# Zero-operand filler matmuls across the tensor engine's stream, with a constant tile and a semaphore to feed them

A Trainium2 kernel in raw Bass, reviewed for correctness before it was run.

## The reference

~~~python
import numpy as np
import jax
import jax.numpy as jnp
def _softmax(x, axis=-1):
    return jax.nn.softmax(x, axis=axis)
def _gelu(x):
    return jax.nn.gelu(x, approximate=True)
def _silu(x):
    return jax.nn.silu(x)
def _sigmoid(x):
    return jax.nn.sigmoid(x)
def _layernorm(x, axis=-1, eps=1e-05):
    m = jnp.mean(x, axis=axis, keepdims=True)
    v = jnp.var(x, axis=axis, keepdims=True)
    return (x - m) / jnp.sqrt(v + eps)
def _scatter_add(tgt, idx, src, axis=0):
    return tgt.at[idx].add(src)
def _segment_sum(src, seg, n):
    return jax.ops.segment_sum(src, seg, n)
kernel_name = 'mk_conv_attn_hybrid_d2_conv_nchw256_r4_1123e7'
def setup_inputs(seed: int=0):
    np.random.seed(seed)
    _w = jnp.asarray
    def _rec_inputs():
        import jax
        import jax.numpy as jnp
        _gk = jax.random.key(seed)
        x = -0.0002928 + 1 * jax.random.normal(jax.random.fold_in(_gk, 1), (4, 64, 16, 16), jnp.float32)
        return x
    x = _rec_inputs()
    def _L0_conv_setup():
        import jax, jax.numpy as jnp
        import numpy as np
        HEADS = 4
        HEAD_DIM = 32
        DIM = 64
        EPS = 1e-12
        key = jax.random.key(seed)
        ks = jax.random.split(key, 5)
        inner = HEADS * HEAD_DIM
        x = jax.random.normal(ks[0], (4, DIM, 16, 16), dtype=jnp.float32)
        g = jax.random.normal(ks[1], (DIM,), dtype=jnp.float32) * 0.02 + 1.0
        w_qkv = jax.random.normal(ks[2], (3 * inner, DIM), dtype=jnp.float32) * DIM ** (-0.5)
        w_out = jax.random.normal(ks[3], (DIM, inner), dtype=jnp.float32) * inner ** (-0.5)
        b_out = jax.random.normal(ks[4], (DIM,), dtype=jnp.float32) * 0.01
        return {'x': x, 'g': g, 'w_qkv': w_qkv, 'w_out': w_out, 'b_out': b_out}
    _L0_conv_all = _L0_conv_setup()
    _L0_conv_in = {k: v for k, v in _L0_conv_all.items() if k in ('g', 'w_qkv', 'w_out', 'b_out')}
    del _L0_conv_all
    def _L1_attn_setup():
        import jax, jax.numpy as jnp
        import numpy as np
        EMBD = 64
        HEAD = 4
        HEAD_DIM = EMBD // HEAD
        key = jax.random.key(seed)
        ks = jax.random.split(key, 5)
        B, S = (16, 256)
        scale = 1.0 / np.sqrt(EMBD)
        return {'x': jax.random.normal(ks[0], (B, S, EMBD), dtype=jnp.float32), 'W_qkv': jax.random.normal(ks[1], (EMBD, 3 * EMBD), dtype=jnp.float32) * scale, 'b_qkv': jax.random.normal(ks[2], (3 * EMBD,), dtype=jnp.float32) * 0.01, 'W_out': jax.random.normal(ks[3], (EMBD, EMBD), dtype=jnp.float32) * scale, 'b_out': jax.random.normal(ks[4], (EMBD,), dtype=jnp.float32) * 0.01}
    _L1_attn_all = _L1_attn_setup()
    _L1_attn_in = {k: v for k, v in _L1_attn_all.items() if k in ('W_qkv', 'b_qkv', 'W_out', 'b_out')}
    del _L1_attn_all
    def _L1_ffn_setup():
        import jax, jax.numpy as jnp
        import numpy as np
        TOP_K = 2
        key = jax.random.key(seed)
        ks = jax.random.split(key, 4)
        B, L, D, H, E = (8, 1024, 64, 256, 8)
        s = 0.02
        return {'x': jax.random.normal(ks[0], (B, L, D), jnp.float32), 'Wg': jax.random.normal(ks[1], (D, E), jnp.float32) * s, 'bg': jnp.zeros((E,), jnp.float32), 'W1': jax.random.normal(ks[2], (E, D, H), jnp.float32) * s, 'b1': jnp.zeros((E, H), jnp.float32), 'W2': jax.random.normal(ks[3], (E, H, D), jnp.float32) * s, 'b2': jnp.zeros((E, D), jnp.float32)}
    _L1_ffn_all = _L1_ffn_setup()
    _L1_ffn_in = {k: v for k, v in _L1_ffn_all.items() if k in ('Wg', 'bg', 'W1', 'b1', 'W2', 'b2')}
    del _L1_ffn_all
    return {'x': x, 'L0_conv_g': _L0_conv_in['g'], 'L0_conv_w_qkv': _L0_conv_in['w_qkv'], 'L0_conv_w_out': _L0_conv_in['w_out'], 'L0_conv_b_out': _L0_conv_in['b_out'], 'L1_attn_W_qkv': _L1_attn_in['W_qkv'], 'L1_attn_b_qkv': _L1_attn_in['b_qkv'], 'L1_attn_W_out': _L1_attn_in['W_out'], 'L1_attn_b_out': _L1_attn_in['b_out'], 'L1_ffn_Wg': _L1_ffn_in['Wg'], 'L1_ffn_bg': _L1_ffn_in['bg'], 'L1_ffn_W1': _L1_ffn_in['W1'], 'L1_ffn_b1': _L1_ffn_in['b1'], 'L1_ffn_W2': _L1_ffn_in['W2'], 'L1_ffn_b2': _L1_ffn_in['b2']}
def reference(x, L0_conv_g, L0_conv_w_qkv, L0_conv_w_out, L0_conv_b_out, L1_attn_W_qkv, L1_attn_b_qkv, L1_attn_W_out, L1_attn_b_out, L1_ffn_Wg, L1_ffn_bg, L1_ffn_W1, L1_ffn_b1, L1_ffn_W2, L1_ffn_b2):
    import jax
    import jax.numpy as jnp
    def _L0_conv_ref(x, g, w_qkv, w_out, b_out):
        import jax, jax.numpy as jnp
        import numpy as np
        HEADS = 4
        HEAD_DIM = 32
        DIM = 64
        EPS = 1e-12
        b, c, h, w = x.shape
        n = h * w
        xn = x * jax.lax.rsqrt(jnp.mean(x * x, axis=1, keepdims=True) + EPS) * g[None, :, None, None]
        qkv = jnp.einsum('bchw,oc->bohw', xn, w_qkv)
        q, k, v = jnp.split(qkv, 3, axis=1)
        def to_bhnd(t):
            return t.reshape(b, HEADS, HEAD_DIM, n).transpose(0, 1, 3, 2)
        q, k, v = (to_bhnd(q), to_bhnd(k), to_bhnd(v))
        scale = HEAD_DIM ** (-0.5)
        sim = jnp.einsum('bhid,bhjd->bhij', q, k) * scale
        attn = jax.nn.softmax(sim, axis=-1)
        out = jnp.einsum('bhij,bhjd->bhid', attn, v)
        out = out.transpose(0, 1, 3, 2).reshape(b, HEADS * HEAD_DIM, h, w)
        return jnp.einsum('bchw,oc->bohw', out, w_out) + b_out[None, :, None, None]
    def _L1_attn_ref(x, W_qkv, b_qkv, W_out, b_out):
        import jax, jax.numpy as jnp
        import numpy as np
        EMBD = 64
        HEAD = 4
        HEAD_DIM = EMBD // HEAD
        B, S, E = x.shape
        qkv = x @ W_qkv + b_qkv
        q, k, v = jnp.split(qkv, 3, axis=-1)
        q = q.reshape(B, S, HEAD, HEAD_DIM).transpose(0, 2, 1, 3)
        k = k.reshape(B, S, HEAD, HEAD_DIM).transpose(0, 2, 1, 3)
        v = v.reshape(B, S, HEAD, HEAD_DIM).transpose(0, 2, 1, 3)
        att = jnp.einsum('bhqd,bhkd->bhqk', q, k) / jnp.sqrt(jnp.float32(HEAD_DIM))
        causal = jnp.tril(jnp.ones((S, S), dtype=bool))
        att = jnp.where(causal, att, -jnp.inf)
        att = jax.nn.softmax(att, axis=-1)
        out = jnp.einsum('bhqk,bhkd->bhqd', att, v)
        out = out.transpose(0, 2, 1, 3).reshape(B, S, E)
        return out @ W_out + b_out
    def _L1_ffn_ref(x, Wg, bg, W1, b1, W2, b2):
        import jax, jax.numpy as jnp
        import numpy as np
        TOP_K = 2
        B, L, D = x.shape
        E = W1.shape[0]
        xf = x.reshape(-1, D)
        gate_logits = xf @ Wg + bg
        top_w, top_i = jax.lax.top_k(gate_logits, TOP_K)
        top_w = jax.nn.softmax(top_w, axis=-1)
        w_dense = jnp.sum(jax.nn.one_hot(top_i, E, dtype=xf.dtype) * top_w[..., None], axis=1)
        out = jnp.zeros_like(xf)
        for e in range(E):
            h = jax.nn.gelu(xf @ W1[e] + b1[e], approximate=False)
            out = out + w_dense[:, e:e + 1] * (h @ W2[e] + b2[e])
        return out.reshape(B, L, D)
    def _gn(v, G=32, eps=1e-05):
        B_, C_, H_, W_ = v.shape
        g = v.reshape(B_, G, C_ // G, H_, W_)
        m = jnp.mean(g, axis=(2, 3, 4), keepdims=True)
        s = jnp.var(g, axis=(2, 3, 4), keepdims=True)
        return ((g - m) / jnp.sqrt(s + eps)).reshape(v.shape)
    def _ln_c(v, eps=1e-06):
        m = jnp.mean(v, axis=1, keepdims=True)
        s = jnp.var(v, axis=1, keepdims=True)
        return (v - m) / jnp.sqrt(s + eps)
    def _ln_t(v, eps=1e-05):
        m = jnp.mean(v, axis=-1, keepdims=True)
        s = jnp.var(v, axis=-1, keepdims=True)
        return (v - m) / jnp.sqrt(s + eps)
    def _to_tokens(v):
        B_, C_, H_, W_ = v.shape
        return v.reshape(B_, C_, H_ * W_).transpose(0, 2, 1)
    def _from_tokens(t, like):
        B_, C_, H_, W_ = like.shape
        return t.transpose(0, 2, 1).reshape(B_, C_, H_, W_)
    x = x + _L0_conv_ref(_gn(x), L0_conv_g, L0_conv_w_qkv, L0_conv_w_out, L0_conv_b_out)
    t = _to_tokens(x)
    t = t + _L1_attn_ref(_ln_t(t), L1_attn_W_qkv, L1_attn_b_qkv, L1_attn_W_out, L1_attn_b_out)
    t = t + _L1_ffn_ref(_ln_t(t), L1_ffn_Wg, L1_ffn_bg, L1_ffn_W1, L1_ffn_b1, L1_ffn_W2, L1_ffn_b2)
    x = _from_tokens(t, x)
    return x
_drawn_inputs = setup_inputs
def setup_inputs(seed=0):
    import zlib
    import numpy as np
    out = dict(_drawn_inputs(seed))
    spreads = {'L1_ffn_bg': (0.0, 0.413), 'L1_ffn_b1': (0.0, 2.0), 'L1_ffn_b2': (0.0, 0.628)}
    factors = {'L0_conv_g': 5.889,
     'L0_conv_b_out': 32.844,
     'L1_attn_b_qkv': 29.685,
     'L1_attn_b_out': 32.614,
     'L1_ffn_W1': 14.0,
     'L1_ffn_Wg': 2.725}
    for name, (base, spread) in spreads.items():
        noise = np.random.default_rng([zlib.crc32(name.encode()), seed]).standard_normal(out[name].shape)
        drawn = base * np.exp(spread * noise) if base else spread * noise
        out[name] = jnp.asarray(drawn.astype(out[name].dtype))
    for name, factor in factors.items():
        out[name] = (out[name] * factor).astype(out[name].dtype)
    return out
~~~

## The kernel before

This version passed the check below.

~~~python
from contextlib import ExitStack
import concourse.bass as bass
from concourse import mybir
F32 = mybir.dt.float32
F32R = mybir.dt.float32r
BF16 = mybir.dt.bfloat16
U32 = mybir.dt.uint32
ALU = mybir.AluOpType
ACT = mybir.ActivationFunctionType
AX = mybir.AxisListType
P = 128
MASKED = -1e30
STEPS = (("center", 0, 0), ("scale", 0, 1), ("newton", 0, 4), ("project", 0, 6), ("maxima", 0, 9),
         ("probs", 0, 15), ("values", 0, 20), ("residual", 0, 25),
         ("center", 1, 27), ("scale", 1, 29), ("newton", 1, 32), ("project", 1, 34), ("maxima", 1, 37),
         ("probs", 1, 43), ("values", 1, 48), ("residual", 1, 53),
         ("center", 2, 55), ("scale", 2, 57), ("newton", 2, 60), ("gate", 2, 62))
SKEW = 10
def schedule(images):
    order = sorted((at + SKEW * b, b, i) for i, (_, _, at) in enumerate(STEPS) for b in range(images))
    return [(STEPS[i][0], STEPS[i][1], b) for _, b, i in order]
def hybrid_block(nc, x, g0, wqkv0, wout0, bout0, wqkv1, bqkv1, wout1, bout1, wg, bg, w1, b1, w2, b2, out):
    B, C, HH, WW = x.shape
    T = HH * WW
    H = 4
    D0 = wqkv0.shape[0] // 3 // H
    D1 = wqkv1.shape[1] // 3 // H
    E, _, F = w1.shape
    KT = T // P
    FT = F // P
    NK = E * FT
    TT = B * T // P
    HALF = B * T // 2
    assert (B, C, T, H, D0, D1, E, F) == (4, 64, 256, 4, 32, 16, 8, 256)
    SCALE = (float(D0) ** -0.5, float(D1) ** -0.5)
    EPS = (1e-12, 1e-5, 1e-5)
    GN_EPS = 1e-5
    L1 = T + P
    ORDER = schedule(B)
    SPREAD_AT = [max(e + 3, FT * e) for e in range(E)]
    seat, nth, follows = {}, {}, {}
    holder, kinds = [None] * 8, {}
    def take(key, first, n=1):
        kind = key[0]
        seat[key] = first
        nth[key] = kinds.get(kind, 0)
        kinds[kind] = nth[key] + 1
        follows[key] = sorted({k for k in holder[first:first + n] if k is not None}, key=str)
        for i in range(first, first + n):
            holder[i] = key
    take(("prep_g",), 0)
    take(("prep_t",), 2, 2)
    until = [0] * 8
    def place(key, i, last, n=1):
        first = min((f for f in range(0, 9 - n, n)), key=lambda f: max(until[f:f + n]))
        assert max(until[first:first + n]) <= i, key
        until[first:first + n] = [last + 1] * n
        take(key, first, n)
    for i, (step, l, b) in enumerate(ORDER):
        if step == "center":
            place(("norm", l, b), i, ORDER.index(("newton", l, b)))
        elif step == "project":
            place(("yq", l, b), i, i)
            place(("yk", l, b), i, i)
        elif step == "maxima":
            place(("s", l, b, 0), i, i, 2)
            place(("s", l, b, 1), i, i, 2)
        elif step == "probs":
            place(("t", l, b, 0), i, i, 2)
            place(("t", l, b, 1), i, i, 2)
        elif step == "values":
            place(("pv", l, b), i, i)
        elif step == "residual":
            place(("o", l, b), i, i)
        elif step == "gate":
            place(("logits", l, b), i, i)
        if (step, l, b) == ("values", 1, 0):
            place(("shift",), i, ORDER.index(("residual", 1, 0)))
    for k in range(NK):
        take(("h", k), 2 * (k % 2), 2)
    take(("gate_t",), 7)
    for e in range(E):
        take(("y", e), 4 + e % 2)
        take(("w", e), 6 + e % 2)
    with ExitStack() as ctx:
        def sb(name, shape, dt=F32):
            return ctx.enter_context(nc.sbuf_tensor(name, shape, dt))
        sems = {}
        def sem(name):
            if name not in sems:
                sems[name] = ctx.enter_context(nc.semaphore(name))
            return sems[name]
        bank = ctx.enter_context(nc.psum_tensor("bank", [P, 8, 512], F32))
        def ps(key, lo=0, hi=512, p0=0, p1=P, i=0):
            return bank[p0:p1, seat[key] + i, lo:hi]
        def two(key, lo=0, hi=512):
            return bank[:, seat[key]:seat[key] + 2, lo:hi]
        def full(key):
            return sem("full_" + key[0])
        def free(key):
            return sem("free_" + key[0])
        def claim(pe, key):
            for k in follows[key]:
                pe.wait_ge(free(k), nth[k] + 1)
        def filled(eng, key):
            eng.wait_ge(full(key), nth[key] + 1)
        def emptied(eng, key):
            eng.wait_ge(free(key), nth[key] + 1)
        X = sb("x", [P, B, T])
        dev = sb("dev", [P, B, T])
        sq = sb("sq", [P, B, T])
        rs2 = sb("rs2", [P, B, T])
        xr = sb("xr", [P, B, T])
        XN = sb("xn", [P, B, T])
        Q = sb("q", [P, B, L1])
        K = sb("k", [P, B, L1])
        V1 = sb("v1", [P, B, KT, H, 32])
        mx = sb("mx", [P, B, H, KT])
        diag = sb("diag", [P, B, H, KT, P], F32R)
        pr = sb("pr", [P, B, H, KT * T])
        rden = sb("rden", [P, B, T])
        dr = sb("dr", [P, B, T])
        att = sb("att", [P, B, T])
        ident = sb("ident", [P, P])
        identb = sb("identb", [P, P], BF16)
        cmask = sb("cmask", [P, 2, P], BF16)
        onesf = sb("onesf", [P, 32])
        onesr = sb("onesr", [P, P], F32R)
        avg = sb("avg", [P, P])
        centering = sb("centering", [P, P])
        pairs = sb("pairs", [P, P])
        eps = sb("eps", [P, 3])
        iota = sb("iota", [P, E])
        sel = sb("sel", [2 * E, E, 2, C], F32R)
        st6 = sb("st6", [P, B, 6])
        mv = sb("mv", [P, B, 2])
        gt = sb("gt", [P, 6, B])
        grow = sb("grow", [P, C])
        wq0 = sb("wq0", [P, 3, C])
        wg0 = sb("wg0", [P, 3, 2, C])
        w0t = sb("w0t", [P, 3, P])
        wo0 = sb("wo0", [P, P])
        wo0t = sb("wo0t", [P, P])
        bcol = sb("bcol", [P, 2])
        w_raw = sb("w_raw", [P, 3 * C])
        wgate = sb("wgate", [P, E])
        w_qk = sb("w_qk", [P, 2, H, 32])
        bqkv = sb("bqkv", [P, 3])
        wo1t = sb("wo1t", [P, 2, C])
        w1_sb = sb("w1_sb", [P, E, F])
        w2_sb = sb("w2_sb", [P, NK, C])
        b1_raw = sb("b1_raw", [NK, P])
        b2_raw = sb("b2_raw", [E, 2, C])
        b1c = sb("b1c", [P, NK])
        b2c = sb("b2c", [P, E])
        bgate = sb("bgate", [P, E])
        lg = sb("lg", [P, TT, E])
        m8 = sb("m8", [P, TT, 8])
        i8 = sb("i8", [P, TT, 8], U32)
        i2 = sb("i2", [P, 2, TT])
        df = sb("df", [P, TT])
        th = sb("th", [P, TT])
        wt = sb("wt", [P, 2, TT])
        eq = sb("eq", [P, 2, TT, E])
        wd = sb("wd", [P, TT // 2, 2, E])
        wT = sb("wT", [2 * E, 2, HALF], F32R)
        hid = sb("hid", [P, 3, 2, HALF])
        wc = sb("wc", [P, 2, HALF])
        yw = sb("yw", [P, 2, HALF])
        acc = sb("acc", [P, HALF])
        ld = {n: sem("ld_" + n) for n in ("x", "a", "g", "b", "c", "w1", "w2")}
        stored = sem("stored")
        consts = sem("consts")
        cst = sem("cst")
        stats = sem("stats")
        gact = sem("gact")
        prep_v = sem("prep_v")
        prep_g = sem("prep_g")
        prep_a = sem("prep_a")
        S = {(n, l): sem(f"{n}{l}") for l in range(3) for n in ("dev", "sq", "lnv", "r0", "rs2", "xr", "t2", "xn")}
        S |= {(n, l): sem(f"{n}{l}") for l in range(2) for n in ("diag", "lden", "rden", "dr", "a", "att")}
        gsteps = sem("gsteps")
        tanh = sem("tanh")
        wt_hi = sem("wt_hi")
        hused = sem("hused")
        summed = sem("summed")
        result = sem("result")
        block = ctx.enter_context(nc.Block())
        def f32(ap):
            return ap.bitcast(F32)
        xo = x.rearrange("b c h w -> c b (h w)")
        oo = out.rearrange("b c h w -> c b (h w)")
        @block.sync
        def _(sp):
            sp.dma_start(X[0:C, :, :], xo).then_inc(ld["x"], 16)
            sp.dma_start(wo0[0:C, :], wout0).then_inc(ld["g"], 16)
            sp.dma_start(wo0[C:P, :], wout0).then_inc(ld["g"], 16)
            sp.dma_start(b1_raw[:, :], b1.rearrange("e (j p) -> (e j) p", p=P)).then_inc(ld["g"], 16)
            for r in range(2):
                sp.dma_start(b2_raw[:, r, :], b2).then_inc(ld["g"], 16)
            for p0 in (0, C):
                sp.dma_start(w_raw[p0:p0 + C, :], wqkv1).then_inc(ld["c"], 16)
            for l, b_ in ((0, bout0), (1, bout1)):
                for p0 in (0, C):
                    sp.dma_start(bcol[p0:p0 + C, l:l + 1], b_.rearrange("(c o) -> c o", o=1)).then_inc(ld["b"], 16)
            sp.wait_ge(consts, 3)
            sp.dma_start(wgate[0:C, :], wg).then_inc(ld["c"], 16)
            sp.dma_start(bgate[:, :], bg.partition_broadcast(P)).then_inc(ld["c"], 16)
            bh = bqkv1.rearrange("(s h d o) -> h s d o", s=3, h=H, o=1)
            for h in range(H):
                for s in range(3):
                    sp.dma_start(bqkv[32 * h:32 * h + D1, s:s + 1], bh[h, s]).then_inc(ld["b"], 16)
            for h in range(H):
                for r in range(2):
                    sp.dma_start(wo1t[32 * h:32 * h + D1, r, :], wout1[D1 * h:D1 * h + D1, :]).then_inc(ld["b"], 16)
            for p0 in (0, C):
                sp.dma_start(w1_sb[p0:p0 + C, :, :], w1.rearrange("e c f -> c e f")).then_inc(ld["w1"], 16)
            sp.dma_start(w2_sb[:, :, :], w2.rearrange("e (j p) c -> p (e j) c", p=P)).then_inc(ld["w2"], 16)
            sp.wait_ge(result, 1)
            sp.dma_start(oo[:, 0:2, :], acc[0:C, :].rearrange("p (b t) -> p b t", b=2)).then_inc(stored, 16)
            sp.wait_ge(stored, 32)
        LD_B = 16 * (4 + 3 * H + 2 * H)
        @block.gpsimd
        def _(pool):
            nc.gpsimd.memset(wgate[:, :], 0.0).then_inc(consts, 1)
            nc.gpsimd.memset(bqkv[:, :], 0.0).then_inc(consts, 1)
            nc.gpsimd.memset(wo1t[:, :, :], 0.0).then_inc(consts, 1)
            nc.gpsimd.memset(ident[:, :], 0.0).then_inc(consts, 1)
            nc.gpsimd.memset(pairs[:, :], 0.5).then_inc(consts, 1)
            nc.gpsimd.memset(cmask[:, :, :], 0.0).then_inc(consts, 1)
            pool.wait_ge(consts, 6)
            nc.gpsimd.affine_select(out=ident[:, :], in_=ident[:, :], compare_op=ALU.not_equal, fill=1.0,
                                    base=0, pattern=[[-1, P]], channel_multiplier=1).then_inc(consts, 1)
            pv = pairs[:, :].rearrange("p (g r) -> p g r", r=2)
            nc.gpsimd.affine_select(out=pv, in_=pv, compare_op=ALU.is_ge, fill=0.0, base=0,
                                    pattern=[[-2, C], [0, 2]], channel_multiplier=1).then_inc(consts, 1)
            nc.gpsimd.affine_select(out=cmask[:, 0, :], in_=cmask[:, 0, :], compare_op=ALU.is_ge, fill=MASKED,
                                    base=0, pattern=[[-1, P]], channel_multiplier=1).then_inc(consts, 1)
            nc.gpsimd.affine_select(out=cmask[:, 1, :], in_=cmask[:, 1, :], compare_op=ALU.is_ge, fill=MASKED,
                                    base=0, pattern=[[1, P]], channel_multiplier=-1).then_inc(consts, 1)
            pool.wait_ge(consts, 8)
            nc.gpsimd.affine_select(out=pv, in_=pv, compare_op=ALU.is_ge, fill=0.0, base=1,
                                    pattern=[[2, C], [0, 2]], channel_multiplier=-1).then_inc(consts, 1)
            nc.gpsimd.iota(iota[:, :], pattern=[[1, E]], base=0, channel_multiplier=0,
                           allow_small_or_imprecise_dtypes=True).then_inc(consts, 1)
            nc.gpsimd.memset(w_qk[:, :, :, :], 0.0).then_inc(consts, 1)
            nc.gpsimd.memset(V1[:, :, :, :, :], 0.0).then_inc(consts, 1)
            def pad_qk():
                pool.wait_ge(ld["c"], 16 * 4)
                pool.wait_ge(consts, 13)
                nc.gpsimd.tensor_copy(w_qk[:, :, :, 0:D1],
                                      w_raw[:, 0:2 * C].rearrange("p (s h d) -> p s h d", s=2, h=H)).then_inc(prep_g, 1)
            def scale(l, b):
                pool.wait_ge(S["r0", l], b + 1)
                nc.gpsimd.tensor_tensor(xr[:, b, :], dev[:, b, :], sq[:, b, :], ALU.mult).then_inc(S["xr", l], 1)
            def maxima(l, b):
                for p in range(2):
                    emptied(pool, ("s", l, b, p))
                    for h in (2 * p, 2 * p + 1):
                        for q in range(KT):
                            nc.gpsimd.tensor_scalar(diag[:, b, h, q, :], ident[:, :], mx[:, b, h, q:q + 1], -1.0,
                                                    ALU.mult, ALU.mult).then_inc(S["diag", l], 1)
            for step, l, b in ORDER:
                if step == "scale" and l == 0:
                    scale(l, b)
                if step == "maxima":
                    maxima(l, b)
                    if (l, b) == (0, 0):
                        pad_qk()
            for e in range(E):
                emptied(pool, ("y", e))
                if e == 0:
                    nc.gpsimd.tensor_tensor(acc[0:C, :], yw[0:C, 0, :], X[0:C, 0:2, :].rearrange("p b t -> p (b t)"), ALU.add).then_inc(summed, 1)
                    pool.wait_ge(summed, 1)
                    nc.gpsimd.tensor_tensor(acc[C:P, :], yw[C:P, 0, :], X[C:P, 2:4, :].rearrange("p b t -> p (b t)"), ALU.add).then_inc(summed, 1)
                elif e < E - 1:
                    pool.wait_ge(summed, e + 1)
                    nc.gpsimd.tensor_tensor(acc[:, :], acc[:, :], yw[:, e % 2, :], ALU.add).then_inc(summed, 1)
        @block.scalar
        def _(act):
            act.dma_start(X[C:P, :, :], xo).then_inc(ld["x"], 16)
            act.dma_start(wq0[:, :, :], wqkv0.rearrange("(t p) c -> p t c", p=P)).then_inc(ld["a"], 16)
            act.dma_start(grow[:, :], g0.partition_broadcast(P)).then_inc(ld["a"], 16)
            nc.scalar.preload_act_table_set("natural_log_exp_and_others")
            act.wait_ge(stats, 4)
            nc.scalar.activation(gt[:, 3, :], gt[:, 2, :], ACT.Ln).then_inc(gact, 1)
            act.wait_ge(gact, 1)
            nc.scalar.activation(gt[:, 3, :], gt[:, 3, :], ACT.Exp, scale=-0.5).then_inc(gact, 1)
            def prep_transposed():
                filled(act, ("prep_t",))
                nc.scalar.activation(w0t[:, :, :], ps(("prep_t",), 0, 3 * P).rearrange("p (t o) -> p t o", t=3),
                                     ACT.Copy, scale=-0.5).then_inc(prep_a, 1)
                nc.scalar.activation(wo0t[:, :], ps(("prep_t",), 0, P, i=1), ACT.Copy).then_inc(prep_a, 1)
                nc.scalar.activation(b1c[:, :], ps(("prep_t",), P, P + NK, i=1), ACT.Copy).then_inc(prep_a, 1)
                nc.scalar.activation(b2c[:, :], ps(("prep_t",), 2 * P, 2 * P + E, i=1), ACT.Copy).then_inc(free(("prep_t",)), 1)
            def center(l, b):
                act.wait_ge(S["dev", l], b + 1)
                centred = ps(("norm", l, b), 0, T) if l else dev[:, b, :]
                nc.scalar.activation(sq[:, b, :], centred, ACT.Square).then_inc(S["sq", l], 1)
            def scale(l, b):
                key = ("norm", l, b)
                filled(act, key)
                nc.scalar.activation(sq[:, b, :], ps(key, T, 2 * T), ACT.Ln, bias=eps[:, l:l + 1]).then_inc(S["lnv", l], 1)
                act.wait_ge(S["lnv", l], b + 1)
                nc.scalar.activation(sq[:, b, :], sq[:, b, :], ACT.Exp, scale=-0.5).then_inc(S["r0", l], 1)
                act.wait_ge(S["r0", l], b + 1)
                nc.scalar.activation(rs2[:, b, :], sq[:, b, :], ACT.Square).then_inc(S["rs2", l], 1)
            def project(l, b):
                key = ("yq", l, b)
                filled(act, key)
                if l == 0:
                    nc.scalar.activation(Q[:, b, :], ps(key, 0, L1), ACT.Copy).then_inc(free(key), 1)
                else:
                    act.wait_ge(consts, 14)
                    nc.scalar.activation(V1[:, b, 0, :, 0:D1], ps(key, T, T + C).rearrange("p (h d) -> p h d", h=H), ACT.Copy)
                    if b == 0:
                        act.wait_ge(ld["b"], LD_B)
                    nc.scalar.activation(Q[:, b, 0:T], ps(key, 0, T), ACT.Identity, bias=bqkv[:, 0:1]).then_inc(free(key), 1)
            def probs(l, b):
                n = (512, L1)[l]
                for p in range(2):
                    key = ("t", l, b, p)
                    filled(act, key)
                    nc.scalar.activation(pr[:, b, 2 * p:2 * p + 2, 0:n], two(key, 0, n), ACT.Exp,
                                         scale=SCALE[l]).then_inc(free(key), 1)
            def values(l, b):
                key = ("pv", l, b)
                filled(act, key)
                nc.scalar.activation(rden[:, b, :], ps(key, T, 2 * T), ACT.Ln).then_inc(S["lden", l], 1)
                act.wait_ge(S["lden", l], b + 1)
                nc.scalar.activation(rden[:, b, :], rden[:, b, :], ACT.Exp, scale=-1.0).then_inc(S["rden", l], 1)
            run = {"center": center, "scale": scale, "project": project, "probs": probs, "values": values}
            for step, l, b in ORDER:
                if step in run:
                    run[step](l, b)
                if (step, l, b) == ("center", 0, 0):
                    prep_transposed()
            def gelus(k):
                filled(act, ("h", k))
                if k >= 3:
                    e, j = divmod(k - 3, FT)
                    if j == FT - 1:
                        filled(act, ("y", e))
                    else:
                        act.wait_ge(hused, e + 1)
                nc.scalar.activation(hid[:, k % 3, :, :], two(("h", k)), ACT.Gelu,
                                     bias=b1c[:, k:k + 1]).then_inc(free(("h", k)), 1)
            def spread_out(k):
                for e in range(E):
                    if SPREAD_AT[e] == k:
                        key = ("w", e)
                        filled(act, key)
                        if e >= 2:
                            emptied(act, ("y", e - 2))
                        nc.scalar.activation(wc[:, e % 2, :], ps(key), ACT.Copy).then_inc(free(key), 1)
            for k in range(NK):
                gelus(k)
                if k == 0:
                    act.wait_ge(gsteps, 3)
                    nc.scalar.activation(th[:, :], df[:, :], ACT.Tanh, scale=0.5).then_inc(tanh, 1)
                spread_out(k)
                if k == 2:
                    filled(act, ("gate_t",))
                    nc.scalar.activation(wT[:, 0, :], ps(("gate_t",), p1=2 * E), ACT.Copy).then_inc(wt_hi, 1)
            act.wait_ge(result, 1)
            act.dma_start(oo[:, 2:4, :], acc[C:P, :].rearrange("p (b t) -> p b t", b=2)).then_inc(stored, 16)
            act.wait_ge(stored, 32)
        @block.vector
        def _(dve):
            nc.vector.memset(onesf[:, :], 1.0)
            nc.vector.memset(avg[:, :], 1.0 / P)
            nc.vector.memset(centering[:, :], 1.0)
            for l in range(3):
                i = nc.vector.memset(eps[:, l:l + 1], EPS[l])
            i.then_inc(cst, 1)
            dve.wait_ge(cst, 1)
            nc.vector.tensor_copy(onesr[:, :], centering[:, :]).then_inc(cst, 1)
            dve.wait_ge(consts, 7)
            nc.vector.tensor_copy(identb[:, :], ident[:, :]).then_inc(cst, 1)
            dve.wait_ge(cst, 2)
            nc.vector.tensor_tensor(centering[:, :], ident[:, :], avg[:, :], ALU.subtract).then_inc(cst, 1)
            dve.wait_ge(ld["x"], 32)
            for b in range(B):
                i = nc.vector.bn_stats(st6[:, b, :], X[:, b, :])
            i.then_inc(stats, 1)
            dve.wait_ge(stats, 1)
            for b in range(B):
                i = nc.vector.bn_aggr(mv[:, b, :], st6[:, b, :])
            i.then_inc(stats, 1)
            dve.wait_ge(ld["a"], 32)
            for t in range(3):
                for r in range(2):
                    i = nc.vector.tensor_tensor(wg0[:, t, r, :], wq0[:, t, :], grow[:, :], ALU.mult)
            i.then_inc(prep_v, 1)
            filled(dve, ("prep_g",))
            gmv = ps(("prep_g",), 0, 2 * B).rearrange("p (b s) -> p b s", s=2)
            nc.vector.tensor_tensor(gt[:, 0, :], mv[:, :, 0], gmv[:, :, 0], ALU.subtract).then_inc(stats, 1)
            dve.wait_ge(stats, 3)
            link = sem("group_chain")
            nc.vector.tensor_tensor(gt[:, 1, :], gt[:, 0, :], gt[:, 0, :], ALU.mult).then_inc(link, 1)
            dve.wait_ge(link, 1)
            nc.vector.scalar_tensor_tensor(gt[:, 2, :], gt[:, 1, :], GN_EPS, gmv[:, :, 1], ALU.add, ALU.add).then_inc(stats, 1)
            dve.wait_ge(gact, 2)
            nc.vector.tensor_tensor(gt[:, 4, :], gt[:, 3, :], gt[:, 3, :], ALU.mult).then_inc(link, 1)
            dve.wait_ge(link, 2)
            nc.vector.tensor_tensor(gt[:, 5, :], gt[:, 4, :], gt[:, 2, :], ALU.mult).then_inc(link, 1)
            dve.wait_ge(link, 3)
            nc.vector.tensor_scalar(gt[:, 4, :], gt[:, 5, :], -0.5, 1.5, ALU.mult, ALU.add).then_inc(link, 1)
            dve.wait_ge(link, 4)
            nc.vector.tensor_tensor(gt[:, 0, :], gt[:, 3, :], gt[:, 4, :], ALU.mult).then_inc(link, 1)
            dve.wait_ge(link, 5)
            nc.vector.scalar_tensor_tensor(gt[:, 1, :], gmv[:, :, 0], -1.0, gt[:, 0, :], ALU.mult, ALU.mult).then_inc(free(("prep_g",)), 1)
            emptied(dve, ("prep_g",))
            for b in range(B):
                nc.vector.tensor_scalar(dev[:, b, :], X[:, b, :], gt[:, 0, b:b + 1], gt[:, 1, b:b + 1],
                                        ALU.mult, ALU.add).then_inc(S["dev", 0], 1)
            def selectors():
                for e in range(E):
                    for s in range(2):
                        i = nc.vector.tensor_copy(sel[:, e, s, :], ident[0:2 * E, E * s + e:E * s + e + 1].to_broadcast([2 * E, C]))
                i.then_inc(cst, 1)
            def newton(l, b):
                key = ("norm", l, b)
                if l:
                    dve.wait_ge(S["r0", l], b + 1)
                    nc.vector.scalar_tensor_tensor(xr[:, b, :], ps(key, 0, T), -0.5, sq[:, b, :],
                                                   ALU.mult, ALU.mult).then_inc(S["xr", l], 1)
                dve.wait_ge(S["rs2", l], b + 1)
                nc.vector.scalar_tensor_tensor(rs2[:, b, :], ps(key, T, 2 * T), EPS[l], rs2[:, b, :],
                                               ALU.add, ALU.mult).then_inc(free(key), 1)
                emptied(dve, key)
                dve.wait_ge(S["xr", l], b + 1)
                nc.vector.scalar_tensor_tensor(XN[:, b, :], rs2[:, b, :], -3.0, xr[:, b, :], ALU.add, ALU.mult).then_inc(S["xn", l], 1)
            def project(l, b):
                key = ("yk", l, b)
                filled(dve, key)
                if l == 0:
                    nc.vector.tensor_copy(K[:, b, :], ps(key, 0, L1)).then_inc(free(key), 1)
                else:
                    dve.wait_ge(consts, 14)
                    nc.vector.tensor_copy(V1[:, b, 1, :, 0:D1], ps(key, T, T + C).rearrange("p (h d) -> p h d", h=H))
                    if b == 0:
                        dve.wait_ge(ld["b"], LD_B)
                    nc.vector.tensor_scalar(K[:, b, 0:T], ps(key, 0, T), bqkv[:, 1:2], None, ALU.add).then_inc(free(key), 1)
            def maxima(l, b):
                for p in range(2):
                    key = ("s", l, b, p)
                    filled(dve, key)
                    heads = slice(2 * p, 2 * p + 2)
                    if l == 0:
                        i = nc.vector.tensor_reduce(mx[:, b, heads, :], two(key).rearrange("p h (q t) -> p h q t", q=KT), AX.X, ALU.max)
                    else:
                        nc.vector.tensor_reduce(mx[:, b, heads, 0], two(key, 0, P), AX.X, ALU.max)
                        i = nc.vector.tensor_reduce(mx[:, b, heads, 1], two(key, P, L1), AX.X, ALU.max)
                    i.then_inc(free(key), 1)
            def values(l, b):
                key = ("pv", l, b)
                dve.wait_ge(S["rden", l], b + 1)
                nc.vector.tensor_tensor(dr[:, b, :], ps(key, T, 2 * T), rden[:, b, :], ALU.mult).then_inc(S["dr", l], 1)
                nc.vector.tensor_tensor(att[:, b, :], ps(key, 0, T), rden[:, b, :], ALU.mult).then_inc(free(key), 1)
                dve.wait_ge(S["dr", l], b + 1)
                emptied(dve, key)
                nc.vector.scalar_tensor_tensor(att[:, b, :], dr[:, b, :], 2.0, att[:, b, :], ALU.subtract,
                                               ALU.mult).then_inc(S["att", l], 1)
            def residual(l, b):
                key = ("o", l, b)
                if b == 0:
                    dve.wait_ge(ld["b"], LD_B)
                if (l, b) == (1, 0):
                    filled(dve, ("shift",))
                    nc.vector.tensor_tensor(bcol[:, 1:2], bcol[:, 1:2], ps(("shift",), 0, 1), ALU.add).then_inc(free(("shift",)), 1)
                    emptied(dve, ("shift",))
                filled(dve, key)
                nc.vector.scalar_tensor_tensor(X[:, b, :], X[:, b, :], bcol[:, l:l + 1], ps(key, 0, T),
                                               ALU.add, ALU.subtract).then_inc(free(key), 1)
            def gate(l, b):
                key = ("logits", l, b)
                filled(dve, key)
                nc.vector.tensor_tensor(lg[:, KT * b:KT * b + KT, :], ps(key, 0, KT * E).rearrange("p (t e) -> p t e", e=E),
                                        bgate[:, :].rearrange("p (o e) -> p o e", o=1).to_broadcast([P, KT, E]),
                                        ALU.add).then_inc(free(key), 1)
            run = {"newton": newton, "project": project, "maxima": maxima,
                   "values": values, "residual": residual, "gate": gate}
            for step, l, b in ORDER:
                if step in run:
                    run[step](l, b)
                if (step, l, b) == ("project", 0, 0):
                    selectors()
            for b in range(B):
                emptied(dve, ("logits", 2, b))
            for t in range(TT):
                i = nc.vector.max(m8[:, t, :], lg[:, t, :])
            i.then_inc(gsteps, 1)
            dve.wait_ge(gsteps, 1)
            for t in range(TT):
                i = nc.vector.max_index(i8[:, t, :], m8[:, t, :], lg[:, t, :])
            i.then_inc(gsteps, 1)
            nc.vector.tensor_tensor(df[:, :], m8[:, :, 0], m8[:, :, 1], ALU.subtract).then_inc(gsteps, 1)
            dve.wait_ge(gsteps, 2)
            for s in range(2):
                i = nc.vector.tensor_copy(i2[:, s, :], i8[:, :, s])
            i.then_inc(gsteps, 1)
            dve.wait_ge(tanh, 1)
            nc.vector.tensor_scalar(wt[:, 0, :], th[:, :], 0.5, 0.5, ALU.mult, ALU.add)
            nc.vector.tensor_scalar(wt[:, 1, :], th[:, :], -0.5, 0.5, ALU.mult, ALU.add).then_inc(gsteps, 1)
            dve.wait_ge(gsteps, 5)
            for s in range(2):
                i = nc.vector.tensor_tensor(eq[:, s, :, :], iota[:, :].rearrange("p (o e) -> p o e", o=1).to_broadcast([P, TT, E]),
                                            i2[:, s, :].rearrange("p (t o) -> p t o", o=1).to_broadcast([P, TT, E]), ALU.is_equal)
            i.then_inc(gsteps, 1)
            dve.wait_ge(gsteps, 6)
            for s in range(2):
                i = nc.vector.tensor_tensor(eq[:, s, :, :], eq[:, s, :, :],
                                            wt[:, s, :].rearrange("p (t o) -> p t o", o=1).to_broadcast([P, TT, E]), ALU.mult)
            i.then_inc(gsteps, 1)
            dve.wait_ge(gsteps, 7)
            ev = eq[:, :, :, :].rearrange("p s (a j) e -> p s a j e", a=2)
            for a in range(2):
                i = nc.vector.tensor_tensor(wd[:, :, a, :], ev[:, 0, a, :, :], ev[:, 1, a, :, :], ALU.add)
            i.then_inc(gsteps, 1)
            dve.wait_ge(wt_hi, 1)
            nc.vector.tensor_tensor(wT[:, 1, :], ps(("gate_t",), p1=2 * E), f32(wT[:, 0, :]), ALU.subtract).then_inc(free(("gate_t",)), 1)
            for e in range(E):
                filled(dve, ("y", e))
                emptied(dve, ("w", e))
                if e >= 2:
                    dve.wait_ge(summed, e)
                nc.vector.scalar_tensor_tensor(yw[:, e % 2, :], ps(("y", e)), b2c[:, e:e + 1], wc[:, e % 2, :],
                                               ALU.add, ALU.mult).then_inc(free(("y", e)), 1)
            dve.wait_ge(summed, E)
            emptied(dve, ("y", E - 1))
            nc.vector.tensor_tensor(acc[:, :], acc[:, :], yw[:, (E - 1) % 2, :], ALU.add).then_inc(result, 1)
        @block.tensor
        def _(pe):
            mm = nc.tensor.matmul
            pe.wait_ge(consts, 11)
            pe.wait_ge(stats, 2)
            mm(ps(("prep_g",), 0, 2 * B), pairs[:, :], mv[:, :, :].rearrange("p b s -> p (b s)"), start=True, stop=True).then_inc(full(("prep_g",)), 1)
            pe.wait_ge(prep_v, 1)
            for t in range(3):
                nc.tensor.transpose(ps(("prep_t",), P * t, P * t + P), wg0[:, t, :, :].rearrange("p r c -> p (r c)"), ident[:, :])
            pe.wait_ge(ld["g"], 16 * 5)
            nc.tensor.transpose(ps(("prep_t",), 0, P, i=1), wo0[:, :], ident[:, :])
            nc.tensor.transpose(ps(("prep_t",), P, P + NK, i=1), b1_raw[:, :], ident[0:NK, 0:NK])
            nc.tensor.transpose(ps(("prep_t",), 2 * P, 2 * P + E, i=1), b2_raw[:, :, :].rearrange("p r c -> p (r c)"),
                                ident[0:E, 0:E]).then_inc(full(("prep_t",)), 1)
            def center(l, b):
                key = ("norm", l, b)
                claim(pe, key)
                if l:
                    emptied(pe, ("o", l - 1, b))
                    mm(ps(key, 0, T), centering[:, :], X[:, b, :], start=True, stop=True).then_inc(S["dev", l], 1)
            def scale(l, b):
                key = ("norm", l, b)
                pe.wait_ge(S["sq", l], b + 1)
                mm(ps(key, T, 2 * T), avg[:, :], sq[:, b, :], start=True, stop=True).then_inc(full(key), 1)
            def project(l, b):
                q, k = ("yq", l, b), ("yk", l, b)
                claim(pe, q)
                claim(pe, k)
                if b == 0:
                    if l == 0:
                        pe.wait_ge(prep_a, 1)
                    else:
                        pe.wait_ge(prep_g, 1)
                pe.wait_ge(S["xn", l], b + 1)
                up, low = XN[0:C, b, :], XN[C:P, b, :]
                if l == 0:
                    mm(ps(q, 0, T), w0t[0:C, 0, :], up, start=True, stop=True)
                    mm(ps(k, 0, T), w0t[C:P, 1, :], low, start=True, stop=True)
                    mm(ps(q, T, T + P), up[:, 0:P], w0t[0:C, 2, :], start=True, stop=True).then_inc(full(q), 1)
                    mm(ps(k, T, T + P), low[:, P:T], w0t[C:P, 2, :], start=True, stop=True).then_inc(full(k), 1)
                else:
                    wq, wk = (w_qk[:, s, :, :].rearrange("p h d -> p (h d)") for s in range(2))
                    mm(ps(q, 0, T), wq[0:C, :], up, start=True, stop=True)
                    mm(ps(k, 0, T), wk[C:P, :], low, start=True, stop=True)
                    mm(ps(q, T, T + C), up[:, 0:P], w_raw[0:C, 2 * C:3 * C], start=True, stop=True).then_inc(full(q), 1)
                    mm(ps(k, T, T + C), low[:, P:T], w_raw[C:P, 2 * C:3 * C], start=True, stop=True).then_inc(full(k), 1)
            def blocks(ap):
                return ap.rearrange("p (n c) -> p n c", c=P)[:, 0:3:2, :]
            def twice(ap):
                return ap.rearrange("p (o t) -> p o t", o=1).to_broadcast([P, 2, ap.shape[-1]])
            def bank_of(kind, l, b, h):
                return lambda lo, hi: ps((kind, l, b, h // 2), lo, hi, i=h % 2)
            def maxima(l, b):
                for p in range(2):
                    claim(pe, ("s", l, b, p))
                emptied(pe, ("yq", l, b))
                emptied(pe, ("yk", l, b))
                for q in range(KT):
                    n = T if l == 0 else P * (q + 1)
                    c = (T if l == 0 else P) * q
                    for h in range(H):
                        r = slice(32 * h, 32 * h + 32)
                        i = mm(bank_of("s", l, b, h)(c, c + n), Q[r, b, P * q:P * q + P], K[r, b, 0:n],
                               start=(q == 0), stop=True, skip_group_check=True)
                        if l == 0 and q == KT - 1 and h % 2:
                            i.then_inc(full(("s",)), 1)
                if l:
                    for h in range(H):
                        i = mm(blocks(bank_of("s", l, b, h)(0, L1)), identb[:, :], twice(cmask[:, 0, :]), start=False, stop=True,
                               skip_group_check=True)
                        if h % 2:
                            i.then_inc(full(("s",)), 1)
            def probs(l, b):
                for p in range(2):
                    claim(pe, ("t", l, b, p))
                for h in range(H):
                    o = bank_of("t", l, b, h)
                    pe.wait_ge(S["diag", l], 8 * b + 2 * h + 2)
                    rows = diag[:, b, h, :, :].rearrange("p q c -> p (q c)")
                    if l == 0:
                        mm(o(0, 512).rearrange("p (t q) -> p t q", t=KT), onesr[:, :], twice(rows), start=True, stop=True, skip_group_check=True)
                    else:
                        mm(o(0, T), onesr[:, :], rows, start=True, stop=True, skip_group_check=True)
                        mm(o(T, L1), onesr[:, :], rows[:, P:T], start=False, stop=True, skip_group_check=True)
                        mm(blocks(o(0, L1)), identb[:, :], twice(cmask[:, 1, :]), start=False, stop=True, skip_group_check=True)
                for t in range(KT):
                    q0 = P * t if l else 0
                    for h in range(H):
                        r = slice(32 * h, 32 * h + 32)
                        i = mm(bank_of("t", l, b, h)(T * t, T * t + T - q0), K[r, b, P * t:P * t + P], Q[r, b, q0:T],
                               start=False, stop=True, skip_group_check=True)
                        if t == KT - 1 and h % 2:
                            i.then_inc(full(("t",)), 1)
            def values(l, b):
                key = ("pv", l, b)
                claim(pe, key)
                for p in range(2):
                    emptied(pe, ("t", l, b, p))
                for den in range(2):
                    for t in range(KT):
                        q0 = P * t if l else 0
                        for h in range(H):
                            if l == 0:
                                w = (Q, K)[t][:, b, T + D0 * h:T + D0 * h + D0]
                            else:
                                w = V1[:, b, t, h, :]
                            if den:
                                w = onesf[:, :]
                            i = mm(ps(key, T * den + q0, T * den + T, 32 * h, 32 * h + 32), w,
                                   pr[:, b, h, T * t:T * t + T - q0],
                                   start=(t == 0), stop=True, skip_group_check=True)
                i.then_inc(full(key), 1)
            def residual(l, b):
                key = ("o", l, b)
                if (l, b) == (1, 0):
                    claim(pe, ("shift",))
                    pe.wait_ge(ld["b"], LD_B)
                    mm(ps(("shift",), 0, 1), wo1t[:, :, :].rearrange("p r c -> p (r c)"), bqkv[:, 2:3], start=True, stop=True).then_inc(full(("shift",)), 1)
                claim(pe, key)
                if (l, b) == (0, 0):
                    pe.wait_ge(prep_a, 2)
                pe.wait_ge(S["att", l], b + 1)
                w = wo0t[:, :] if l == 0 else wo1t[:, :, :].rearrange("p r c -> p (r c)")
                mm(ps(key, 0, T), w, att[:, b, :], start=True, stop=True).then_inc(full(key), 1)
            def gate(l, b):
                key = ("logits", l, b)
                claim(pe, key)
                pe.wait_ge(S["xn", l], b + 1)
                for t in range(KT):
                    i = mm(ps(key, E * t, E * t + E), XN[:, b, P * t:P * t + P], wgate[:, :], start=True, stop=True)
                i.then_inc(full(key), 1)
            run = {"center": center, "scale": scale, "project": project, "maxima": maxima, "probs": probs,
                   "values": values, "residual": residual, "gate": gate}
            for step, l, b in ORDER:
                if step == "center" and (l, b) == (1, 0):
                    pe.wait_ge(cst, 4)
                if step in run:
                    run[step](l, b)
            def up(k):
                key = ("h", k)
                claim(pe, key)
                if k == 0:
                    pe.wait_ge(ld["w1"], 32)
                    pe.wait_ge(S["xn", 2], B)
                e, j = divmod(k, FT)
                for s in range(2):
                    r = slice(C * s, C * s + C)
                    i = mm(ps(key, i=s), w1_sb[r, e, P * j:P * j + P],
                           XN[r, 2 * s:2 * s + 2, :].rearrange("p b t -> p (b t)"), start=True, stop=True)
                i.then_inc(full(key), 1)
            def down(k):
                e, j = divmod(k, FT)
                key = ("y", e)
                if j == 0:
                    claim(pe, key)
                emptied(pe, ("h", k))
                for s in range(2):
                    i = mm(ps(key, p0=C * s, p1=C * s + C), w2_sb[:, k, :], hid[:, k % 3, s, :],
                           start=(j == 0), stop=(j == FT - 1))
                i.then_inc(*((full(key), 1) if j == FT - 1 else (hused, 1)))
            def spread(e):
                key = ("w", e)
                claim(pe, key)
                if e == 0:
                    emptied(pe, ("gate_t",))
                    pe.wait_ge(cst, 5)
                w = sel[:, e, :, :].rearrange("p s c -> p (s c)")
                mm(ps(key), w, wT[:, 0, :], start=True, stop=False)
                mm(ps(key), w, wT[:, 1, :], start=False, stop=True).then_inc(full(key), 1)
            up(0)
            up(1)
            pe.wait_ge(ld["w2"], 16)
            for k in range(NK):
                if 2 <= k + 1 < NK:
                    up(k + 1)
                if k == 1:
                    claim(pe, ("gate_t",))
                    pe.wait_ge(gsteps, 8)
                    for j in range(TT // 2):
                        i = nc.tensor.transpose(ps(("gate_t",), P * j, P * j + P, p1=2 * E),
                                                wd[:, j, :, :].rearrange("p s e -> p (s e)"), ident[:, :])
                    i.then_inc(full(("gate_t",)), 1)
                for e in range(E):
                    if SPREAD_AT[e] == k:
                        spread(e)
                down(k)
_INS = ['x', 'L0_conv_g', 'L0_conv_w_qkv', 'L0_conv_w_out', 'L0_conv_b_out', 'L1_attn_W_qkv', 'L1_attn_b_qkv',
        'L1_attn_W_out', 'L1_attn_b_out', 'L1_ffn_Wg', 'L1_ffn_bg', 'L1_ffn_W1', 'L1_ffn_b1', 'L1_ffn_W2', 'L1_ffn_b2']
_OUTS = [((4, 64, 16, 16), 'float32')]
def kernel(**inputs):
    import numpy as _np
    import concourse.bacc as _bacc
    from concourse import mybir as _mybir
    from concourse.bass_utils import run_bass_kernel_spmd as _run
    nc = _bacc.Bacc("TRN2", target_bir_lowering=False, num_devices=1)
    arrays, args = {}, []
    for name in _INS:
        a = _np.ascontiguousarray(inputs[name])
        arrays[f"in_{name}_dram"] = a
        args.append(nc.dram_tensor(f"in_{name}_dram", a.shape, _mybir.dt.from_np(a.dtype), kind="ExternalInput").ap())
    for i, (shape, dtype) in enumerate(_OUTS):
        dt = _mybir.dt.from_np(_np.dtype(dtype))
        args.append(nc.dram_tensor(f"out_{i}_dram", shape, dt, kind="ExternalOutput").ap())
    hybrid_block(nc, *args)
    r = _run(nc, [arrays], core_ids=[0])
    return r.results[0]["out_0_dram"]
~~~

## The change

The tensor engine often waits on other engines between its short bursts of matmuls, so its clock falls back to the slow state. The change fills those waits with matmuls of an all-zero bf16 tile, `still`, which the vector engine sets at the very start and announces on its own semaphore `still_set`. Each filler writes zeros into a PSUM bank that the coming step has already claimed (or, for `prep_g`, that has no earlier holder) and is about to overwrite. No extra bank is needed, and no existing semaphore count moves.

~~~diff
--- before.py
+++ after.py
@@ -124,8 +124,9 @@
         ident = sb("ident", [P, P])
         identb = sb("identb", [P, P], BF16)
         cmask = sb("cmask", [P, 2, P], BF16)
         onesf = sb("onesf", [P, 32])
+        still = sb("still", [P, 512], BF16)
         onesr = sb("onesr", [P, P], F32R)
         avg = sb("avg", [P, P])
         centering = sb("centering", [P, P])
         pairs = sb("pairs", [P, P])
@@ -171,8 +172,9 @@
         ld = {n: sem("ld_" + n) for n in ("x", "a", "g", "b", "c", "w1", "w2")}
         stored = sem("stored")
         consts = sem("consts")
         cst = sem("cst")
+        still_set = sem("still_set")
         stats = sem("stats")
         gact = sem("gact")
         prep_v = sem("prep_v")
         prep_g = sem("prep_g")
@@ -366,8 +368,9 @@
             act.dma_start(oo[:, 2:4, :], acc[C:P, :].rearrange("p (b t) -> p b t", b=2)).then_inc(stored, 16)
             act.wait_ge(stored, 32)
         @block.vector
         def _(dve):
+            nc.vector.memset(still[:, :], 0.0).then_inc(still_set, 1)
             nc.vector.memset(onesf[:, :], 1.0)
             nc.vector.memset(avg[:, :], 1.0 / P)
             nc.vector.memset(centering[:, :], 1.0)
             for l in range(3):
@@ -532,8 +535,13 @@
             nc.vector.tensor_tensor(acc[:, :], acc[:, :], yw[:, (E - 1) % 2, :], ALU.add).then_inc(result, 1)
         @block.tensor
         def _(pe):
             mm = nc.tensor.matmul
+            def idle(key, times, lo=0):
+                for _ in range(times):
+                    mm(ps(key, lo), still[:, 0:P], still[:, lo:512], start=True, stop=True)
+            pe.wait_ge(still_set, 1)
+            idle(("prep_g",), 15)
             pe.wait_ge(consts, 11)
             pe.wait_ge(stats, 2)
             mm(ps(("prep_g",), 0, 2 * B), pairs[:, :], mv[:, :, :].rearrange("p b s -> p (b s)"), start=True, stop=True).then_inc(full(("prep_g",)), 1)
             pe.wait_ge(prep_v, 1)
@@ -551,14 +559,17 @@
                     emptied(pe, ("o", l - 1, b))
                     mm(ps(key, 0, T), centering[:, :], X[:, b, :], start=True, stop=True).then_inc(S["dev", l], 1)
             def scale(l, b):
                 key = ("norm", l, b)
+                if l == 0:
+                    idle(key, 2 if b else 8, T)
                 pe.wait_ge(S["sq", l], b + 1)
                 mm(ps(key, T, 2 * T), avg[:, :], sq[:, b, :], start=True, stop=True).then_inc(full(key), 1)
             def project(l, b):
                 q, k = ("yq", l, b), ("yk", l, b)
                 claim(pe, q)
                 claim(pe, k)
+                idle(q, 2 if l or b else 8)
                 if b == 0:
                     if l == 0:
                         pe.wait_ge(prep_a, 1)
                     else:
@@ -584,8 +595,9 @@
                 return lambda lo, hi: ps((kind, l, b, h // 2), lo, hi, i=h % 2)
             def maxima(l, b):
                 for p in range(2):
                     claim(pe, ("s", l, b, p))
+                idle(("s", l, b, 0), 2)
                 emptied(pe, ("yq", l, b))
                 emptied(pe, ("yk", l, b))
                 for q in range(KT):
                     n = T if l == 0 else P * (q + 1)
@@ -606,8 +618,10 @@
                 for p in range(2):
                     claim(pe, ("t", l, b, p))
                 for h in range(H):
                     o = bank_of("t", l, b, h)
+                    if h % 2 == 0:
+                        idle(("t", l, b, h // 2), 2)
                     pe.wait_ge(S["diag", l], 8 * b + 2 * h + 2)
                     rows = diag[:, b, h, :, :].rearrange("p q c -> p (q c)")
                     if l == 0:
                         mm(o(0, 512).rearrange("p (t q) -> p t q", t=KT), onesr[:, :], twice(rows), start=True, stop=True, skip_group_check=True)
@@ -625,8 +639,9 @@
                             i.then_inc(full(("t",)), 1)
             def values(l, b):
                 key = ("pv", l, b)
                 claim(pe, key)
+                idle(key, 3)
                 for p in range(2):
                     emptied(pe, ("t", l, b, p))
                 for den in range(2):
                     for t in range(KT):
@@ -648,16 +663,18 @@
                     claim(pe, ("shift",))
                     pe.wait_ge(ld["b"], LD_B)
                     mm(ps(("shift",), 0, 1), wo1t[:, :, :].rearrange("p r c -> p (r c)"), bqkv[:, 2:3], start=True, stop=True).then_inc(full(("shift",)), 1)
                 claim(pe, key)
+                idle(key, 2)
                 if (l, b) == (0, 0):
                     pe.wait_ge(prep_a, 2)
                 pe.wait_ge(S["att", l], b + 1)
                 w = wo0t[:, :] if l == 0 else wo1t[:, :, :].rearrange("p r c -> p (r c)")
                 mm(ps(key, 0, T), w, att[:, b, :], start=True, stop=True).then_inc(full(key), 1)
             def gate(l, b):
                 key = ("logits", l, b)
                 claim(pe, key)
+                idle(key, 2)
                 pe.wait_ge(S["xn", l], b + 1)
                 for t in range(KT):
                     i = mm(ps(key, E * t, E * t + E), XN[:, b, P * t:P * t + P], wgate[:, :], start=True, stop=True)
                 i.then_inc(full(key), 1)
~~~

## The check

The check is the build for the chip, then a run in the instruction-level simulator with its race detector on. The run must end, and the outputs must be finite and agree with the reference within bounds. The ways it can end:

A. it passes
B. a data race: two accesses to the same memory (SBUF, PSUM or DRAM) that nothing orders, a PSUM bank conflict among them
C. a semaphore race: a wait that different increments can meet, or an increment or clear that is not ordered with a wait and can change what the wait sees
D. deadlock or hang: instructions wait on each other for ever, whether the build finds the cycle, the simulator stops, or the run times out
E. NaN or inf turns up in an output or on the way
F. wrong values: finite, but they differ from the reference by more than the check allows
G. a read of memory that was never written or still holds another tile's data, or an access out of bounds
H. the build refuses the kernel: no space, an operand or instruction that the hardware rules do not allow, or a check of the builder such as low-precision accumulation
I. the chip stops the program with an error

## The review, before the run

**What a filler does.** `mm(ps(key, lo), still[:, 0:P], still[:, lo:512], start=True, stop=True)` writes columns `lo` to 511 of one bank on 128 partitions. That is at most 512 fp32, exactly one bank. With `lo=0` the moving operand is [128, 512], and with `lo=T` it is [128, 256]; both match the output. bf16 operands into fp32 PSUM already occur in the `identb`/`cmask` matmuls.

**Bank ownership (highest risk).** A filler may only write after the bank's last reader is done.
- `prep_g`: bank 0 has no earlier holder, and the vector engine reads it only after the real matmul raises `full(("prep_g",))`.
- `scale`, `l == 0` only: `center` has already run `claim(pe, key)`. `place` reserves the bank until `newton`. At this layer nothing sits in columns 0..T, because `centred` is `dev` in SBUF. For `l >= 1`, where the bank holds the centred values, the guard `if l == 0` omits the filler.
- `project`: both `claim` calls come first, and only the `yq` bank is written.
- `maxima`: both `s` pairs are claimed, and the filler goes to bank 0 of pair 0.
- `probs`: both `t` pairs are claimed. At `h == 2` the filler targets pair 1, bank 0, not the pair 0 banks filled at `h` 0 and 1.
- `values`, `residual`, `gate`: each filler directly follows `claim(pe, key)`. `shift` stays reserved through `residual(1, 0)`, so `o` sits in another bank.

**Wider footprint.** Some fillers write columns 256 to 511 where the real step does not, as for `o` and `logits`. `free` must therefore cover every reader of the earlier holder.
- In `norm`, the scalar engine's reads reach the freeing vector instruction through `lnv`, `r0` and `rs2`.
- In `pv`, they reach it through `lden` and `rden`.
- In `yq` and `yk` at layer 1, the `V1` read precedes the freeing instruction on the same engine. The passing version already relied on that completion order for the `V1` data.

**Written bits.** "PSUM — Partial Sum Buffer" in the Trainium skill says that a starting matmul clears the bits of the whole bank over the quadrants it writes. The doubtful places are steps that later use `start=False`.
- `maxima`, layer 0: the filler sets all 512 columns. The `q == 0` matmul starts on 128 partitions and clears them. `q == 1` then overwrites columns 256..511.
- `maxima`, layer 1: `q == 1` overwrites 128..383, and the mask adds to 0..127 and 256..383.
- `probs`: each head's first matmul has `start=True` over 128 partitions.
- `values`: each quadrant's `t == 0` matmul starts, clearing that quadrant. `t == 1` then accumulates as before.
- Even a bit left set would add to zero here.

Every filler closes its own group. The only groups left open across steps belong to `y`, which gets no fillers.

**Order on the tensor engine.** Filler and real matmul share one in-order engine, and readers wait on the real matmul's increment. Full-array writes followed by 32-row tile writes into one bank already existed in `probs`. Full-array writes followed by 32-column tiles in `values` are new, but follow the same program order.

**The constant.** `memset(still[:, :], 0.0)` covers all that is read. `pe.wait_ge(still_set, 1)` precedes the first filler, and nothing writes the tile again. A separate semaphore leaves the `cst` waits of 1, 2, 4 and 5 intact.

**Deadlock.** The one new wait depends on the vector engine's first instruction, which waits for nothing. Fillers carry no waits or increments, so all other counts are unchanged.

**Space.** The tiles add up to about 160 KB per partition, and `still` adds 1 KiB of that. This is below the roughly 208 KiB that "SBUF — State Buffer" in the Trainium skill calls usable. Semaphores number about 90 of the 256 on the core, of which some are reserved.

**Numerics.** Zero times zero gives finite zeros, and every column read later is written by a real matmul. Stale filler zeros are never read as results.

**Least trust:** the filler in `values`, where full-bank writes meet quadrant-wise starts and accumulation. The per-quadrant `start=(t == 0)` closes it.

A 94%, B 2%, C 0.5%, D 0.5%, E 0.5%, F 1%, G 0.5%, H 0.8%, I 0.2%

Forecast: A.

## The result

The version passed the check. It also gave the right result on a Trainium2 chip.

## An earlier try

An earlier version of this change failed with a data race:

~~~text
PsumBankConflict: PSUM bank conflict (core 0): Activation READ(bank) and the earlier PE WRITE(bank) both use PSUM bank 3, partitions 0-31, and nothing orders them: the earlier instruction is PE instruction #138 and engine Activation is only synchronized with PE instructions through #136. Two engines may not access one 2048-byte PSUM bank within the same 32-partition quadrant at the same time, reads included and whether or not their bytes overlap (here partitions 0-127 on PE and 0-127 on Activation): the bank is one single-ported RAM per partition and the hardware does not arbitrate. On trn2 the NEFF runs to completion and NRT reports TRAINIUM_NC_ERROR_TYPE_PSUM_COLLISION (NRT_EXEC_COMPLETED_WITH_ERR, code 1004), a colliding read can return corrupted data and a colliding Activation or DVE write is mostly dropped; measured for every pairing of a PE write, an Activation read or write and a DVE read or write in one block, clean across quadrants and across banks. Order the two with a semaphore wait, or put them on different banks. (neuron-cc's scheduler fences such pairs, in a pass concourse does not run; Tile serializes the accesses to each PSUM bank.)
[cut]
~~~

From that version to this one:

~~~diff
--- before.py
+++ after.py
@@ -560,7 +560,8 @@
                     mm(ps(key, 0, T), centering[:, :], X[:, b, :], start=True, stop=True).then_inc(S["dev", l], 1)
             def scale(l, b):
                 key = ("norm", l, b)
-                idle(key, 2 if l or b else 8, T)
+                if l == 0:
+                    idle(key, 2 if b else 8, T)
                 pe.wait_ge(S["sq", l], b + 1)
                 mm(ps(key, T, 2 * T), avg[:, :], sq[:, b, :], start=True, stop=True).then_inc(full(key), 1)
             def project(l, b):
~~~

## Why

The earlier try settles the riskiest place. The only difference from it is the guard `if l == 0:` around the filler in `scale`. Without the guard, the race detector reported Activation reading PSUM bank 3 with no order against PE instruction #138, and Activation synchronized only through #136.

Counting explains those numbers.
- The prologue issues 15 fillers, the `prep_g` matmul and six transposes, which is 22 instructions.
- The steps ahead of `center(1, 0)` in `ORDER` add 113: `scale` 15, `project` 24, `maxima` 20, `probs` 32, `values` 19 and `residual` 3.
- Counting matmuls and transposes but not waits, the centering matmul of image 0 is therefore #136. `scale(1, 0)` follows at once, so its two fillers are #137 and #138.
- Walking `place` through the same order puts `("norm", 1, 0)` in bank 3, as the message says.

The race is between that bank's own step and its own reader. The centering matmul ends with `.then_inc(S["dev", l], 1)`. The scalar engine waits `act.wait_ge(S["dev", l], b + 1)` and squares columns 0 to T straight out of PSUM. The real `avg` matmul into the same bank comes after `pe.wait_ge(S["sq", l], b + 1)`, so it follows that read. The fillers stood before this wait. They wrote only columns T to 511, so no needed byte was touched. Sharing the bank and the partitions was enough.

At layer 0 the same filler is safe. `centred` is `dev[:, b, :]` in SBUF, and `center` issues only the claim for this bank. The first PSUM reader passes `filled(act, key)`, which the `avg` matmul raises after the fillers.

The `prep_g` fillers need no claim, since their bank has no earlier holder, and they come before the matmul that raises `full(("prep_g",))`. Every other filler sits between the claim of its bank and the first increment that lets anyone read it.
- `project`, `values`, `residual` and `gate` raise the `full` of the filler's bank only on later matmuls of the same step.
- `maxima` raises `full(("s",))` only in its last matmuls.
- `probs` issues the fillers for both pairs in its first loop, and `full(("t",))` comes in the second.

The claim orders each of these fillers behind the earlier holder's freeing instruction. A filler placed before its `claim` could lose that order (not run).

The written bits also hold. Each accumulation that later uses `start=False` begins again with a starting matmul after the filler: `start=(q == 0)` in `maxima`, `start=True` per head in `probs`, and `start=(t == 0)` per quadrant in `values`. In `probs`, the target `h // 2` keeps the second filler off the banks already filled for heads 0 and 1. A fixed target of pair 0 would have overwritten head 0's bank with zeros (not run).

The tile `still` is written once, by the vector engine's first instruction. The tensor engine passes `pe.wait_ge(still_set, 1)` before the first use.

The evidence shows one clean run in the simulator and one right result on the chip. It does not show whether the fillers made the kernel faster, nor whether fillers with non-zero data or other counts would pass.

## On a chip

A simulator pass says nothing here about whether zero-operand fillers keep the clock in its fast state, which is their purpose; the Trainium skill page "TensorE: Matmul & The Clock Gate" ties that state to array activity in a free-running window. The right result on the chip confirms the values of that run, but no timing is shown.

## The review in hindsight

The forecast was right. The deciding step was this line: "For `l >= 1`, where the bank holds the centred values, the guard `if l == 0` omits the filler." It singled out the very place where the earlier try failed.

The reason given there is imprecise. With `lo=T` the filler would not overwrite the centred values in columns 0 to T. The danger without the guard is that the scalar engine may be reading the bank, after `act.wait_ge(S["dev", l], b + 1)`, while the fillers write other columns of it. The rule that opens the review's step on bank ownership, that a filler may write only "after the bank's last reader is done", was then tested mainly through `claim`. A claim covers earlier holders only, not a reader of the current holder that an early increment has already released.

The "least trust" went to `values`. There nothing reads the bank until the final matmul raises `full(key)`, and the starts per quadrant close the question of the bits. The guard in `scale` carried more weight, since without it the bank of `norm` at layers 1 and 2 would be the only one a reader may enter before the fillers of its step.

## What to carry to other kernels

When extra writes are slipped into a PSUM bank, checking that the earlier holder has let go is not enough. Look for any increment already issued for the current holder that lets another engine read the bank, and check that the writes come before it or behind the signals of all the readers it releases, and that they destroy nothing still to be read. Compare whole banks and partition quadrants: disjoint columns and zero data do not make two engines' accesses safe.
